# A change to a kernel

A Trainium2 kernel in raw Bass. Each change is traced through the code before it is run; then its result is given, and at the end why.

## The inputs

The reference program's inputs, by name, type and shape:

~~~text
x: float32 [3125, 256]
src: int32 [53125]
dst: int32 [53125]
edge_weight: float32 [53125]
L1_gnn_W_heads: float32 [8, 64, 256]
L1_gnn_b_heads: float32 [8, 64]
L1_gnn_a_heads: float32 [8, 128]
L1_gnn_g_heads: float32 [8, 64]
L1_gnn_beta_heads: float32 [8, 64]
L1_gnn_W_out: float32 [256, 512]
L1_gnn_b_out: float32 [256]
L1_gnn_a_out: float32 [512]
L1_gnn_g_out: float32 [256]
L1_gnn_beta_out: float32 [256]
~~~

## The kernel

This version passes the check below. Parts that the changes do not touch are left out, as marked.

~~~python
import concourse.bass as bass
from concourse import mybir
from contextlib import ExitStack
F32 = mybir.dt.float32
I32 = mybir.dt.int32
BF16 = mybir.dt.bfloat16
FP16 = mybir.dt.float16
U16 = mybir.dt.uint16
ALU = mybir.AluOpType
ACT = mybir.ActivationFunctionType
AX = mybir.AxisListType
P = 128
N = 3125
C = 256
HALF = C // 2
E = 53125
HEADS, D = 8, 64
HD = HEADS * D
T = -(-N // P)
LAST = N - (T - 1) * P
COLS = 420
FULL = E // COLS
TAIL = E - FULL * COLS
GP = 2
GROUPS = (E + T * (GP * P - 1)) // (GP * P)
CHUNKS = GROUPS * GP
QUAD = 4
# ... lines 28 to 30 left out
TILE_AT = 4
ROUNDS = CHUNKS // SLOTS
W1 = HD + HEADS
W2 = C + 1
BATCH = 10
BATCHES = COLS // BATCH
CODE = 1 << 13
ACT_COLS = (3, 4, 4, 4)
CUT = (0, 14 * SLOTS, CHUNKS)
WIDEST = max(CUT[1], CHUNKS - CUT[1])
SPREAD = 52
RING = 2
FIELDS = 5 * P
SLOT_W = BATCH * (FIELDS + WIDEST) // 2
BLOCK = 5
HEAD_BLOCKS = [range(t, min(T, t + 4)) for t in range(0, T, 4)]
EPS = 1e-5
ALPHA = 0.2
GROUP = GP * P
def tiles_done(groups):
    return sum(1 for t in range(T) if (E + (t + 1) * (GROUP - 1)) // GROUP <= groups)
# ... lines 52 to 57 stand in the diff
EARLY = BLOCKS[-3].stop
assert tiles_done(GROUPS) == T and all(1 <= len(b) <= 2 for b in BLOCKS) and len(BLOCKS) < 16
assert CHUNKS % SLOTS == 0 and CHUNKS <= 512 and P * COLS >= E and FULL < P and COLS % BATCH == 0
assert SLOT_W <= 12 * HD and T % BLOCK == 0 and all(c % 2 == 0 for c in CUT)
def build(nc, x, src, dst, edge_weight, W_heads, b_heads, a_heads, g_heads, beta_heads,
          W_out, b_out, a_out, g_out, beta_out, out):
    ctx = ExitStack()
    with ctx:
# ... lines 66 to 70 left out
        bank = [ctx.enter_context(nc.psum_tensor(f"bank{i}", [P, 512], F32)) for i in range(8)]
        turned = [bank[i][:, 0:QUAD * P // 2].bitcast(BF16) for i in range(2)]
        table_a = nc.dram_tensor("table_a", (T * P, HALF), F32, kind="Internal").ap()
        table_b = nc.dram_tensor("table_b", (T * P, HALF), F32, kind="Internal").ap()
# ... lines 75 to 80 left out
        row_i = sb("row_i", [P, 1], I32)
        row_f = sb("row_f", [P, 1])
        ident = sb("ident", [P, P])
        ident_bf = sb("ident_bf", [P, P], BF16)
        before = sb("before", [P, P], BF16)
        pick = sb("pick", [P, T, T], BF16)
        unsplit = sb("unsplit", [P, T], BF16)
        base_split = sb("base_split", [P, COLS], BF16)
        ones = sb("ones", [P, COLS])
# ... lines 90 to 104 left out
        def row_of(n, width=COLS):
            return scratch2[:, n * COLS:n * COLS + width]
        lo_i, tile_no, pos, pos_i = row_of(0).bitcast(I32), row_of(1).bitcast(BF16)[:, 0:COLS], row_of(2), row_of(3).bitcast(I32)
        summed, base = row_of(4)[0:T, :], row_of(3)[0:T, :]
        base_i, base_part = row_of(0).bitcast(I32)[0:T, :], row_of(4).bitcast(I32)[0:T, :]
        mask_now = row_of(5, 2 * COLS).bitcast(BF16).rearrange("p (a c) -> p a c", a=4)
# ... lines 111 to 115 left out
        at = 2 * W1
# ... lines 117 to 130 left out
        nat = {"src": given[:, 0, :].bitcast(I32), "dst": given[:, 1, :].bitcast(I32)}
# ... lines 132 to 139 left out
        chunk = {"S": pairs(7, FP16), "D": pairs(11, FP16)}
        node_coded = {"S": pairs(8, FP16), "D": pairs(12, FP16)}
        row_mid_f = {"S": given[:, 9, :], "D": given[:, 13, :]}
        on_tile = sb("on_tile", [T, T])
        on_row = sb("on_row", [P, T])
        first_col = sb("first_col", [T, 1])
        cap_i = sb("cap_i", [P, T], I32)
        cap = sb("cap", [P, T])
# ... lines 148 to 151 left out
        tile_of = sb("tile_of", [P, 2])
        group_tile = {o: sb(f"group_tile_{o}", [1, TILE_AT + GROUPS], I32) for o in "SD"}
# ... lines 154 to 157 left out
        oh_lane = [ring_field(r, 0) for r in range(RING)]
        oh_w = [[ring_field(r, 1), ring_field(r, 2, FP16)] for r in range(RING)]
        oh_row = [ring_field(r, 3, FP16) for r in range(RING)]
        oh_node = [ring_field(r, 4, FP16) for r in range(RING)]
        s_lo = {o: sb(f"s_lo_{o}", [P, CHUNKS]) for o in "SD"}
        s_idx = {o: sb(f"s_idx_{o}", [P, CHUNKS], I32) for o in "SD"}
        s_w = {o: sb(f"s_w_{o}", [P, CHUNKS]) for o in "SD"}
        rdeg = sb("rdeg", [P, T, 1])
        rows_near = sb("rows_near", [P, SLOTS // 2, W1])
        rows_far = given[:, :, :].rearrange("p a c -> p (a c)")[:, 0:SLOTS // 2 * W1].rearrange("p (a c) -> p a c", c=W1)
        rows0 = rows_near[:, :, :].rearrange("p a c -> p (a c)")[:, 0:SLOTS * (HALF + 1)].rearrange("p (a c) -> p a c", c=HALF + 1)
# ... lines 169 to 175 stand in the diff
            return (rows_near if a < SLOTS // 2 else rows_far)[:, a % (SLOTS // 2):a % (SLOTS // 2) + n, :]
        oh = sb("oh", [P, SLOTS, P])
        oh_flat = oh[:, :, :].rearrange("p a c -> p (a c)")
        wh = oh_flat[:, 0:4 * C].rearrange("p (k c) -> p k c", c=C)
# ... lines 180 to 193 left out
        def exp_block(n, k):
            at = (n % 2 * 4 + k) * HD
            return given[:, :, :].rearrange("p a c -> p (a c)")[:, at:at + HD]
# ... lines 197 to 216 left out
        q_edges = {k: sem(f"q_edges_{k}") for k in ("src", "dst", "w")}
# ... lines 218 to 221 left out
        rows_scaled = sem("rows_scaled")
# ... lines 223 to 230 left out
        counted = sem("counted")
# ... lines 232 to 236 left out
        columns_added = sem("columns_added")
        base_made = sem("base_made")
        placed_in = sem("placed_in")
# ... lines 240 to 243 left out
        edges_sorted = sem("edges_sorted")
# ... lines 245 to 253 left out
        chunks_summed = sem("chunks_summed")
# ... lines 255 to 283 left out
        gained = sem("gained")
        offset_in_psum = sem("offset_in_psum")
        offset_added = sem("offset_added")
        exp_ready = sem("exp_ready")
# ... lines 288 to 294 stand in the diff
            if phase == 0 and step >= CUT[1] // QUAD:
                return 2, "D", 0, batch_after(step - CUT[1] // QUAD)
            return (1, "S", 1, batch_after(step)) if phase == 0 else (3, "D", 1, batch_after(step))
        def tile_numbers(engine, o, at, n):
            return nc.values_load_multi_w_load_instructions(
                group_tile[o][0:1, bass.ds(at, n)], engines=[engine], min_val=0, max_val=T - 1,
                skip_runtime_bounds_check_because="clamped to T - 1 when made")[1]
        block = ctx.enter_context(nc.Block())
        @block.sync
        def _(sp):
            sp.wait_ge(q_pad, 3)
            for k, d, a in (("src", src, nat["src"]), ("dst", dst, nat["dst"]), ("w", edge_weight, nat_w)):
                sp.dma_start(a[0:FULL, :], d[0:FULL * COLS].rearrange("(p c) -> p c", c=COLS)).then_inc(q_edges[k], 16)
                sp.dma_start(a[FULL:FULL + 1, 0:TAIL], d[FULL * COLS:E][None, :]).then_inc(q_edges[k], 16)
            sp.dma_start(wh[:, :, :], W_heads.rearrange("(k q) d f -> (q d) k f", q=2)).then_inc(q_weights, 16)
            sp.wait_ge(q_pad, 4)
            for q in range(2):
                for s in range(2):
                    sp.dma_start(ah[D * q:D * q + D, q + HEADS * s:q + HEADS * s + 18 * 3 + 1:18],
# ... lines 314 to 322 left out
            for table, half in ((table_a, 0), (table_b, 1)):
                sp.dma_start(table.rearrange("(t p) c -> p t c", p=P),
                             work[:, :, half * HALF:(half + 1) * HALF]).then_inc(tab_ab, 16)
            sp.wait_ge(edges_sorted, 4)
# ... lines 327 to 332 left out
            for o, table, width, landed in (("1", table_1, W1, tab_1), ("2", table_2, W2, tab_2)):
                for t in range(T):
                    sp.wait_ge(dense_dve[o], t + 1)
                    sp.dma_start(table[t * P:(t + 1) * P, :], (stage_1 if o == "1" else stage_2)[:, t % 4, 0:width]).then_inc(landed[t % 4], 16)
# ... lines 337 to 343 left out
        def _(pool):
            nc.gpsimd.iota(iota_i[:, :], pattern=[[1, 512]], base=0, channel_multiplier=0).then_inc(iota_made, 1)
            nc.gpsimd.iota(row_i[:, :], pattern=[[0, 1]], base=0, channel_multiplier=1).then_inc(iota_made, 1)
# ... lines 347 to 352 left out
            def gather_layer0(phase, order, table):
                for c in range(CHUNKS):
                    if c in CUT:
                        pool.wait_ge(edges_sorted, phase * 2 + CUT.index(c) + 1)
                    pool.wait_ge(chunks_summed, phase * CHUNKS + c + 1)
                    gather(table, rows0[:, c % SLOTS, 0:HALF], order, c)
            def gather_layer1(o, table, width):
                for c in range(CHUNKS):
                    if c >= SLOTS and o == "1":
                        pool.wait_ge(msg_ready[o], c + 1 - SLOTS)
                    elif c >= SLOTS:
                        pool.wait_ge(sum_ready[o], (c - SLOTS) // GP + 1)
                    gather(table, row_slots(c % SLOTS, 1)[:, 0, 0:width], "S", c)
            linked = [0]
            def link(ins):
                linked[0] += 1
                ins.then_inc(pool_chain, 1)
                pool.wait_ge(pool_chain, linked[0])
# ... lines 371 to 393 left out
            nc.gpsimd.memset(acc["D"], 0.0).then_inc(acc_zeroed, 1)
            gather_layer0(0, "S", table_a)
            gather_layer0(1, "D", table_b)
            def clear(o, t, width):
                n = next(n for n, b in enumerate(BLOCKS if o == "1" else HEAD_BLOCKS) if t in b)
                pool.wait_ge(featT_psum[o], n + 1 if o == "1" else 4 * (n + 1))
                nc.gpsimd.memset(work[:, t, 0:width], 0.0).then_inc(acc_cleared, 1)
# ... lines 401 to 405 left out
            for n in range(HEAD_EARLY, len(HEAD_BLOCKS) + 3):
                if 2 <= n < len(HEAD_BLOCKS) + 2:
                    pool.wait_ge(head_scales, n - 1)
                    for t in HEAD_BLOCKS[n - 2]:
                        y = work[:, t, :].rearrange("p (h d) -> p h d", h=HEADS)
                        nc.gpsimd.tensor_tensor(y, y, head_var[:, t, :].unsqueeze(2).to_broadcast([P, HEADS, D]), ALU.mult).then_inc(head_normed, 1)
                if n < len(HEAD_BLOCKS):
                    pool.wait_ge(head_sum, n + 1)
                    for t in HEAD_BLOCKS[n]:
                        y = work[:, t, :].rearrange("p (h d) -> p h d", h=HEADS)
                        nc.gpsimd.tensor_tensor(y, y, head_mean[:, t, :].unsqueeze(2).to_broadcast([P, HEADS, D]), ALU.subtract).then_inc(centred, 1)
# ... lines 417 to 422 left out
            for t in range(T):
# ... lines 424 to 426 left out
                nc.gpsimd.tensor_tensor(final[:, t % 4, :], work[:, t, 0:C], xs[:, t, :], ALU.add).then_inc(final_ready, 1)
        @block.scalar
        def _(act):
            def place_fields(part, o, b):
                n = part * BATCHES + b
                act.wait_ge(lane_ready, n + 1)
                for j in range(BATCH):
                    c = b * BATCH + j
                    last = nc.scalar.activation(oh_row[n % RING][:, j, :], oh_lane[n % RING][:, j, :], ACT.Copy,
                                                scale=row_mid_f[o][:, c:c + 1])
                    if j < ACT_COLS[part]:
                        last = nc.scalar.activation(oh_node[n % RING][:, j, :], oh_lane[n % RING][:, j, :], ACT.Copy,
                                                    scale=node_f[o][:, c:c + 1])
                last.then_inc(fields_ready, 1)
            def scale_rows(o, phase, q):
                for k in range(QUAD):
                    c, slot = q * QUAD + k, (q * QUAD + k) % SLOTS
                    act.wait_ge(gathered[slot], 16 * (phase * ROUNDS + c // SLOTS + 1))
# ... lines 445 to 485 left out
            for o, phase in (("S", 0), ("D", 1)):
                for q in range(QUADS):
                    scale_rows(o, phase, q)
                    part, po, h, b = part_beside(phase, q)
# ... lines 490 to 505 left out
            def attend(o):
                heads = HEADS if o == "1" else 1
                def one_hots(q, u):
# ... lines 509 to 511 left out
                    for k in range(QUAD):
                        last = nc.scalar.activation(off_by[:, side + k, :], iota_f[:, 0:P], ACT.Abs, scale=-1.0,
                                                    bias=s_lo["S"][:, bass.ds(q * QUAD + k, 1)])
                    last.then_inc(off_made[o], 1)
                    act.wait_ge(off_made[o], q + 1)
                    nc.scalar.activation(oh[:, u % UNROLL * QUAD:(u % UNROLL + 1) * QUAD, :], off_by[:, side:side + QUAD, :], ACT.Relu,
                                         scale=-1.0, bias=ones[:, 0:1]).then_inc(oh_ready[o], 1)
# ... lines 519 to 557 left out
            def head_features(n):
                w = P * len(HEAD_BLOCKS[n])
                for k in range(4):
                    at = 4 * n + k
                    act.wait_ge(featT_psum["2"], at + 1)
                    if n >= 3:
                        act.wait_ge(dense_psum["2"], HEAD_BLOCKS[n - 3].stop)
                    if n >= 2:
                        act.wait_ge(z_made, at - 7)
# ... lines 567 to 570 left out
                    act.wait_ge(relu_made, at + 1)
                    nc.scalar.activation(e, e, ACT.Exp, scale=-1.0).then_inc(exp_made, 1)
            def head_deviations(n):
                a, b = HEAD_BLOCKS[n].start, HEAD_BLOCKS[n].stop
                act.wait_ge(head_vars, n + 1)
                nc.scalar.activation(head_var[:, a:b, :], head_var[:, a:b, :], ACT.Sqrt, bias=eps[:, :], scale=1.0 / D).then_inc(head_std, 1)
# ... lines 577 to 591 left out
                nc.scalar.activation(rstd[:, a:b], mv[:, a:b, 1], ACT.Sqrt, bias=eps[:, :]).then_inc(std_ready, 1)
            for t in range(T):
                elu_exponential(t)
        @block.tensor
        def _(pe):
            def count_columns(n, t, mask):
                pe.wait_ge(masked, n * T + t + 1)
                nc.tensor.matmul(bank[6][0:T, 0:COLS], pick[:, t, :], mask, start=(t == 0), stop=(t == T - 1)).then_inc(counted, 1)
            def tile_totals(n):
                pe.wait_ge(columns_added, n + 1)
                nc.tensor.matmul(bank[6][:, COLS:COLS + T], summed[:, COLS - 1:COLS].to_broadcast([T, P]), ident[0:T, 0:T],
                                 start=True, stop=True).then_inc(offsets, 1)
            def rank_tile(n, t, mask):
                if t == 0:
                    pe.wait_ge(base_made, n + 1)
                if n == 1:
                    pe.wait_ge(masked, 2 * T + t + 1)
                if t >= len(rank_banks[n]):
                    pe.wait_ge(placed_in, n * T + t + 1 - len(rank_banks[n]))
                to = rank_banks[n][t % len(rank_banks[n])][:, 0:COLS]
                nc.tensor.matmul(to, before[:, :], mask, start=True, stop=False)
                nc.tensor.matmul(to, unsplit[:, t:t + 1].to_broadcast([P, P]), base_split[:, :], start=False, stop=True).then_inc(ranked, 1)
            def tile_row(n):
# ... lines 615 to 621 stand in the diff
            for t in range(T):
                count_columns(0, t, in_tile[:, t, :])
            tile_totals(0)
            pe.wait_ge(q_weights, 16 * 9)
            for k in range(4):
                for m in range(2):
                    nc.tensor.transpose(bank[m][:, k * P:(k + 1) * P], wh[:, k, m * P:(m + 1) * P], ident[:, :])
            for k in range(2):
                for m in range(4):
                    b = bank[2 + m // 2][:, (m % 2) * C + k * P:(m % 2) * C + (k + 1) * P]
                    nc.tensor.transpose(b, wo[:, k, m * P:(m + 1) * P], ident[:, :])
# ... lines 633 to 640 left out
            for k in range(4):
                nc.tensor.matmul(bank[5][:, 0:16], bh_col[:, k:k + 1].to_broadcast([P, P]), ah[:, k * 16:(k + 1) * 16],
                                 start=(k == 0), stop=(k == 3))
            for k in range(2):
                last = nc.tensor.matmul(bank[5][:, 16:18], bo_col[:, k:k + 1].to_broadcast([P, P]), ao[:, k:k + 3:2],
                                        start=(k == 0), stop=(k == 1))
            last.then_inc(pe_chain, 1)
            def place(part, h, b):
                n, at, to = part * BATCHES + b, CUT[h], CUT[h + 1]
                if b == 0 and part >= 2:
                    pe.wait_ge(edges_sorted, part - 1)
                pe.wait_ge(col_ready, n + 1)
                pe.wait_ge(fields_ready, n + 1)
                for j in range(BATCH):
                    start, stop = b == 0 and j == 0, b == BATCHES - 1 and j == BATCH - 1
                    chunks = oh_chunk[n % RING][:, j, 0:to - at]
                    for f, w_bank in enumerate((bank[0], bank[7])):
                        nc.tensor.matmul(w_bank[:, at:to], oh_w[n % RING][f][:, j, :], chunks, start=start, stop=stop)
                    nc.tensor.matmul(bank[1][:, at:to], oh_node[n % RING][:, j, :], chunks, start=start, stop=stop)
                    last = nc.tensor.matmul(bank[2][:, at:to], oh_row[n % RING][:, j, :], chunks, start=start, stop=stop)
                last.then_inc(col_free, 1)
            def sum_rows(o, phase, q):
                pe.wait_ge(oh_ready[o], q + 1)
                for k in range(QUAD):
                    c = q * QUAD + k
                    g, slot = c // GP, c % SLOTS
                    if k == 0:
                        pe.wait_ge(sum_free[o], g + QUAD // GP)
                    pe.wait_ge(rows_scaled, phase * CHUNKS + c + 1)
                    nc.tensor.matmul(sum0(g), oh[:, slot, :], rows0[:, slot, :],
                                     start=(k % GP == 0), stop=(k % GP == GP - 1)).then_inc(chunks_summed, 1)
            for t in range(T):
                if t == 2:
                    pe.wait_ge(w_evac, 1)
# ... lines 675 to 689 stand in the diff
                    at = (t - BLOCKS[n].start) * C
                    if t >= 2:
                        pe.wait_ge(dense_dve["1"], t - 1)
                    for k in range(2):
                        nc.tensor.matmul(bank[2 + t % 2][:, 0:HD], featT[:, n % 2, at + k * P:at + (k + 1) * P], whT[:, k, :],
                                         start=(k == 0), stop=(k == 1))
                    for k in range(2):
                        last = nc.tensor.matmul(scores1(t), featT[:, n % 2, at + k * P:at + (k + 1) * P], ahT[:, k, :],
                                                start=(k == 0), stop=(k == 1))
                    last.then_inc(dense_psum["1"], 1)
            def block_transposes(n):
# ... lines 701 to 703 left out
                for t in BLOCKS[n]:
                    at = (t - BLOCKS[n].start) * C
                    for k in range(2):
                        last = nc.tensor.transpose(bank[0][:, at + k * P:at + (k + 1) * P], norm[:, t, k * P:(k + 1) * P], ident[:, :])
                last.then_inc(featT_psum["1"], 1)
            def beside_rows(q):
                n = q - FIRST - 4
                if 0 <= n - 1 < len(BLOCKS):
                    block_dense(n - 1)
                if 0 <= n < len(BLOCKS):
# ... lines 714 to 719 stand in the diff
                        place(part, h, b)
                    if phase:
                        beside_rows(q)
            for q in range(QUADS, QUADS + 5):
                beside_rows(q)
            def head_transposes(n):
                pe.wait_ge(head_normed, HEAD_BLOCKS[n].stop)
                for k in range(4):
                    if n >= 1:
                        pe.wait_ge(featT_ready["2"], 4 * (n - 1) + k + 1)
                    for t in HEAD_BLOCKS[n]:
                        j = t - HEAD_BLOCKS[n].start
                        last = nc.tensor.transpose(bank[k][:, j * P:(j + 1) * P], work[:, t, k * P:(k + 1) * P], ident[:, :])
                    last.then_inc(featT_psum["2"], 1)
            def head_dense(n):
                pe.wait_ge(z_made, 4 * n + 4)
                for t in HEAD_BLOCKS[n]:
# ... lines 737 to 739 left out
                    for k in range(4):
                        last = nc.tensor.matmul(bank[4 + t % 4][:, 0:C + 2], z_block(n, k)[:, j * P:(j + 1) * P], woT[:, k, :],
                                                start=(k == 0), stop=(k == 3))
                    last.then_inc(dense_psum["2"], 1)
# ... lines 744 to 749 left out
            def attend(o):
                heads, width = (HEADS, HD) if o == "1" else (1, C)
                def transposed(q, u):
                    pe.wait_ge(oh_ready[o], q + 1)
                    for k in range(QUAD):
                        upper = oh[:, u % UNROLL * QUAD + k, :].bitcast(BF16)[:, 1:2 * P:2]
                        last = nc.tensor.transpose(turned[u % 2][:, k * P:(k + 1) * P], upper, ident_bf[:, :])
                    last.then_inc(ohT_psum[o], 1)
                def source_scores(q, u, tiles):
# ... lines 759 to 761 left out
                    for k in range(QUAD):
                        for f in range(3):
                            last = nc.tensor.matmul(bank[2 + u % 2][:, k * heads:(k + 1) * heads], ohT[:, u % 2, k * P:(k + 1) * P],
                                                    s_parts[:, f, bass.ds(tiles[k // 2], 1), 0:heads].rearrange("p t h -> p (t h)"),
                                                    start=(f == 0), stop=(f == 2))
                    last.then_inc(ssrc_ready[o], 1)
                def sums(q, u):
                    for k in range(QUAD):
                        if k % GP == 0:
                            pe.wait_ge(sum_free[o], q * 2 + (k // GP + 1))
# ... lines 772 to 783 left out
                    tiles = tile_numbers(mybir.EngineType.PE, "S", i * (2 * UNROLL) + (TILE_AT + 2), n)
# ... lines 785 to 793 left out
                source_scores(0, 0, tile_numbers(mybir.EngineType.PE, "S", TILE_AT, 2))
# ... lines 795 to 804 left out
        def _(dve):
            v = nc.vector
            linked = [0]
            def link(ins):
                linked[0] += 1
                ins.then_inc(dve_chain, 1)
                dve.wait_ge(dve_chain, linked[0])
            v.memset(nat["src"][:, :], T * P).then_inc(q_pad, 1)
            v.memset(nat["dst"][:, :], T * P).then_inc(q_pad, 1)
# ... lines 814 to 837 left out
            link(v.tensor_copy(unsplit[32:64, :], ident[32:64, 32:32 + T]))
            dve.sem_inc(consts_made, 1)
            dve.sem_inc(chunks_summed, SLOTS)
            dve.sem_inc(col_free, RING)
# ... lines 842 to 846 left out
            def tile_moments(t, before):
                dve.wait_ge(stats_ready, t + (before + 1))
                v.bn_aggr(mv[:, t, :], stats[:, t, :]).then_inc(moments_ready, 1)
            def scales(n, a, b):
                dve.wait_ge(std_ready, n + 1)
                link(v.reciprocal(rstd[:, a:b], rstd[:, a:b]))
                v.scalar_tensor_tensor(out=nbias[:, a:b], in0=mv[:, a:b, 0], scalar=-1.0, in1=rstd[:, a:b],
                                       op0=ALU.mult, op1=ALU.mult).then_inc(nb_ready, 1)
# ... lines 855 to 859 left out
            def weight_bits():
                w = nat_w.bitcast(I32)
                v.tensor_scalar(w_low, w, (1 << 12) - 1, None, ALU.bitwise_and)
                v.tensor_scalar(w_mid, w, 12, 15, ALU.logical_shift_right, ALU.bitwise_and)
            def index_bits(key):
                v.tensor_scalar(row_bits, key, P - 1, 4, ALU.bitwise_and, ALU.logical_shift_left).then_inc(bits_made, 1)
            def mask_tile(t, mask):
                v.tensor_scalar(mask, tile_no, float(t), None, ALU.is_equal).then_inc(masked, 1)
            def add_columns(n):
                dve.wait_ge(counted, T * (n + 1))
                v.tensor_tensor_scan(summed, ones[0:T, :], bank[6][0:T, 0:COLS], 0.0, ALU.mult, ALU.add).then_inc(columns_added, 1)
            def first_positions(n):
                dve.wait_ge(offsets, n + 1)
                link(v.tensor_scalar(cap[:, :], bank[6][:, COLS:COLS + T], float(GP * P - 1), None, ALU.add))
                link(v.tensor_copy(cap_i[:, :], cap[:, :]))
                link(v.tensor_scalar(cap_i[:, :], cap_i[:, :], 8, None, ALU.logical_shift_right))
                link(v.tensor_copy(cap[:, :], cap_i[:, :]))
                link(v.tensor_tensor_scan(cap_sum[:, :], ones[:, 0:T], cap[:, :], 0.0, ALU.mult, ALU.add))
                link(v.tensor_sub(first[:, :], cap_sum[:, :], cap[:, :]))
                link(v.scalar_tensor_tensor(out=on_tile[:, :], in0=first[0:T, :], scalar=float(GP * P), in1=ident[0:T, 0:T],
                                            op0=ALU.mult, op1=ALU.mult))
                link(v.tensor_reduce(first_col[:, :], on_tile[:, :], AX.X, ALU.add))
                dve.wait_ge(columns_added, n + 1)
                link(v.scalar_tensor_tensor(out=base, in0=summed, scalar=first_col[:, :], in1=bank[6][0:T, 0:COLS],
                                            op0=ALU.add, op1=ALU.subtract))
                link(v.tensor_copy(base_i, base))
                v.tensor_scalar(base_part, base_i, 8, None, ALU.logical_shift_right)
                link(v.tensor_scalar(base.bitcast(I32), base_i, 255, None, ALU.bitwise_and))
                v.tensor_copy(base_split[0:T, :], base_part)
                link(v.tensor_copy(base_split[32:32 + T, :], base.bitcast(I32)))
                dve.sem_inc(base_made, 1)
                link(v.tensor_scalar(pos[:, :], iota_f[:, 0:COLS], pad_at[:, :], None, ALU.add))
            def set_positions(n, t, mask):
                dve.wait_ge(ranked, n * T + t + 1)
                if t > 0:
                    dve.wait_ge(placed_in, n * T + t)
                v.copy_predicated(pos[:, :], mask.bitcast(U16), rank_banks[n][t % len(rank_banks[n])][:, 0:COLS]).then_inc(placed_in, 1)
            def group_tiles(n):
                for j in range(2):
                    link(v.tensor_scalar(on_row[:, :], cap_sum[:, :], group_no[:, j:j + 1], 0.0, ALU.is_le, ALU.add,
                                         accum_out=tile_of[:, j:j + 1]))
                v.tensor_scalar(tile_of[:, :], tile_of[:, :], float(T - 1), None, ALU.min).then_inc(tiles_found, 1)
            def chunks_and_lanes(o, n):
                dve.wait_ge(placed_in, (n + 1) * T)
                link(v.tensor_copy(pos_i[:, :], pos[:, :]))
                link(v.tensor_scalar(lo_i[:, :], pos_i[:, :], P - 1, None, ALU.bitwise_and))
                link(v.tensor_copy(lane[o], lo_i[:, :].unsqueeze(2).to_broadcast([P, COLS, 2])))
# ... lines 907 to 913 stand in the diff
                def two(a):
                    return a.rearrange("p j (c two) -> p j c two", two=2)
                def along(a, w, skip=0):
                    return a[:, b * BATCH + skip:(b + 1) * BATCH, :].unsqueeze(2).to_broadcast([P, BATCH - skip, w // 2, 2])
                def across(a, w):
                    return a.rearrange("p (c two) -> p c two", two=2).unsqueeze(1).to_broadcast([P, BATCH, w // 2, 2])
                dve.wait_ge(col_free, n + 1)
                v.tensor_tensor(two(oh_lane[slot]), across(iota_lane[:, :], P), along(lane[o], P), ALU.is_equal).then_inc(lane_ready, 1)
                v.tensor_tensor(two(oh_chunk[slot][:, :, 0:width]), across(iota_chunk[:, CUT[h]:CUT[h + 1]], width),
                                along(chunk[o], width), ALU.is_equal)
                dve.wait_ge(lane_ready, n + 1)
                for f in range(2):
                    v.tensor_tensor(two(oh_w[slot][f]), two(oh_lane[slot]), along(w_coded[f], P), ALU.mult)
                skip = ACT_COLS[part]
                v.tensor_tensor(two(oh_node[slot][:, skip:, :]), two(oh_lane[slot][:, skip:, :]), along(node_coded[o], P, skip),
                                ALU.mult).then_inc(col_ready, 1)
            def merge(part, o, h):
                at, to = CUT[h], CUT[h + 1]
                high, low, node, row = [a[:, at:to].bitcast(I32) for a in (bank[0], bank[7], bank[1], bank[2])]
                s_bits, s_mid = s_odd[:, 0:to - at].bitcast(I32), s_node[:, 0:to - at].bitcast(I32)
                dve.wait_ge(col_free, RING + (part + 1) * BATCHES)
                v.tensor_scalar(s_idx[o][:, at:to], node, 13, (1 << 12) - 1, ALU.logical_shift_right, ALU.bitwise_and)
                link(v.tensor_scalar(s_mid, row, 17, 255, ALU.logical_shift_right, ALU.bitwise_and))
                v.tensor_scalar(s_bits, row, 1, 15 << 12, ALU.logical_shift_right, ALU.bitwise_and)
                link(v.tensor_scalar(s_lo[o][:, at:to], s_mid, -1.0, None, ALU.add))
                link(v.tensor_scalar(s_mid, low, 13, (1 << 12) - 1, ALU.logical_shift_right, ALU.bitwise_and))
                link(v.tensor_tensor(s_bits, s_bits, s_mid, ALU.bitwise_or))
                link(v.tensor_tensor(s_w[o][:, at:to].bitcast(I32), s_bits, high, ALU.bitwise_or))
                dve.sem_inc(edges_sorted, 1)
            def one_hots(o, phase, q):
                dve.wait_ge(chunks_summed, phase * CHUNKS + q * QUAD + QUAD)
                v.tensor_tensor(oh[:, q * QUAD % SLOTS:q * QUAD % SLOTS + QUAD, :],
                                (iota_f[:, 0:P] if phase and q >= FIRST else iota_sum).unsqueeze(1).to_broadcast([P, QUAD, P]),
                                s_lo[o][:, q * QUAD:(q + 1) * QUAD].unsqueeze(2).to_broadcast([P, QUAD, P]),
# ... lines 948 to 952 left out
            def add_sums(o, phase, q, tiles):
                dve.wait_ge(chunks_summed, SLOTS + phase * CHUNKS + QUAD * (q + 1))
# ... lines 955 to 957 left out
            def layer0(o, phase, between):
                one_hots(o, phase, 0)
                for q in range(QUADS + 2):
                    if q % 4 == 0:
                        tiles = tile_numbers(mybir.EngineType.DVE, o, TILE_AT + 2 * q - 4, min(8, GROUPS + 4 - 2 * q))
                    if q + 1 < QUADS:
                        one_hots(o, phase, q + 1)
                    if q >= 2:
                        add_sums(o, phase, q - 2, tiles[q % 4 * 2:q % 4 * 2 + 2])
                    part, po, h, b = part_beside(phase, q)
                    if b is not None:
                        place_batch(part, po, h, b)
                        if b == BATCHES - 1:
                            merge(part, po, h)
                    between(q)
            def degrees(o, a, b):
                link(v.tensor_tensor(rdeg[:, a:b, :], acc[o][:, a:b, HALF:HALF + 1], ones[:, a:b].unsqueeze(2), ALU.max))
                link(v.reciprocal(rdeg[:, a:b, :], rdeg[:, a:b, :]))
            def add_means(o, half, a, b):
                mean = acc[o][:, a:b, 0:HALF]
                link(v.tensor_tensor(mean, mean, rdeg[:, a:b, :].to_broadcast([P, b - a, HALF]), ALU.mult))
                link(v.tensor_tensor(half[:, a:b, :], half[:, a:b, :], mean, ALU.add))
            dve.wait_ge(q_edges["src"], 32)
            split_key(nat["src"])
            for t in range(T):
                mask_tile(t, in_tile[:, t, :])
            add_columns(0)
            dve.wait_ge(q_edges["dst"], 32)
            dve.wait_ge(q_edges["w"], 32)
            weight_bits()
            index_bits(nat["src"])
            first_positions(0)
            group_tiles(0)
            for t in range(T):
                set_positions(0, t, in_tile[:, t, :])
            chunks_and_lanes("S", 0)
            split_key(nat["dst"])
            dve.wait_ge(q_x, 32)
            dve.wait_ge(fields_made, 1)
            dve.wait_ge(w_evac, 1)
            v.tensor_copy(iota_sum, iota_f[:, 0:P])
            link(v.tensor_copy(pairs_kept, pairs_made[:, :]))
# ... lines 1000 to 1031 stand in the diff
                if t >= 4:
                    dve.wait_ge(landed[t % 4], 16 * (t // 4))
                psum = bank[2 + t % 2] if o == "1" else bank[4 + t % 4]
                to = (stage_1 if o == "1" else stage_2)[:, t % 4, :]
                v.tensor_tensor(to[:, 0:width], psum[:, 0:width], bias[o], ALU.add)
                s = scores1(t) if o == "1" else psum[:, width:width + 2]
                b_s = bah if o == "1" else bao
                v.tensor_tensor(s_src[:, t, :], s[:, 0:ns], b_s[:, 0:ns], ALU.add)
                v.tensor_tensor(to[:, width:width + ns], s[:, ns:2 * ns], b_s[:, ns:2 * ns], ALU.add).then_inc(dense_dve[o], 1)
            def block_means(n):
                for t in BLOCKS[n]:
                    last = v.scalar_tensor_tensor(out=xs[:, t, HALF:C], in0=acc["D"][:, t, 0:HALF], scalar=rdeg[:, t, :],
                                                  in1=xs[:, t, HALF:C], op0=ALU.mult, op1=ALU.add)
                link(last)
            def block_rows(n):
                a, b = BLOCKS[n].start, BLOCKS[n].stop
                dve.wait_ge(sum_free["D"], SUMS0 + 2 * (FIRST + n + 1))
                degrees("D", a, b)
# ... lines 1050 to 1052 left out
                for t in BLOCKS[n]:
                    tile_moments(t, T)
            def beside_rows(q):
                if q == 56:
                    dve.wait_ge(sum_free["S"], GROUPS + SUMS0)
                    degrees("S", 0, T)
# ... lines 1059 to 1074 left out
            def beside_sums(q):
                n = q - FIRST - 2
                if 0 <= n - 1 < len(BLOCKS):
                    for t in BLOCKS[n - 1]:
                        dve.wait_ge(moments_ready, 2 * T + t + 1)
                        v.scalar_tensor_tensor(out=work[:, t, 0:C], in0=work[:, t, 0:C], scalar=mv[:, t, 0:1], in1=go[:, :],
                                               op0=ALU.subtract, op1=ALU.mult).then_inc(gained, 1)
# ... lines 1082 to 1089 left out
            def head_sums(tiles):
                for t in tiles:
                    last = v.tensor_reduce(head_mean[:, t, :], per_head(work[:, t, :]), AX.X, ALU.add)
                link(last)
            def head_means(n):
                a, b = HEAD_BLOCKS[n].start, HEAD_BLOCKS[n].stop
                v.tensor_scalar(head_mean[:, a:b, :], head_mean[:, a:b, :], 1.0 / D, None, ALU.mult).then_inc(head_sum, 1)
            def head_centre(n, tiles):
                dve.wait_ge(head_sum, n + 1)
                for t in tiles:
                    v.tensor_tensor(per_head(work[:, t, :]), per_head(work[:, t, :]),
                                    head_mean[:, t, :].unsqueeze(2).to_broadcast([P, HEADS, D]), ALU.subtract).then_inc(centred, 1)
            def head_squares(tiles):
                for t in tiles:
                    dve.wait_ge(squared, t + 1)
                    v.tensor_reduce(head_var[:, t, :], per_head(square_of(t)), AX.X, ALU.add).then_inc(square_used, 1)
# ... lines 1106 to 1121 left out
            def attend(o):
                heads, width = (HEADS, HD) if o == "1" else (1, C)
                acc = work[:, :, 0:width]
                dve.sem_inc(sum_free[o], 4)
                part, rest = [s_parts[:, f, :, 0:heads] for f in range(3)], [r[:, :, 0:heads] for r in s_rest]
# ... lines 1127 to 1131 left out
                v.tensor_copy(part[2], rest[1]).then_inc(s_split, 1)
                def scores(i, q, u):
# ... lines 1134 to 1138 left out
                    v.tensor_tensor(score[:, u % 2, 0:n].rearrange("p (k h) -> p k h", h=heads),
                                    bank[2 + u % 2][:, 0:n].rearrange("p (k h) -> p k h", h=heads),
                                    row_slots(u % UNROLL * QUAD, QUAD)[:, :, width:width + heads], ALU.add).then_inc(z_ready[o], 1)
                    dve.wait_ge(z_ready[o], q + 1)
                    v.scalar_tensor_tensor(out=lrelu[:, u % 2, 0:n], in0=score[:, u % 2, 0:n], scalar=ALPHA,
                                           in1=score[:, u % 2, 0:n], op0=ALU.mult, op1=ALU.max).then_inc(lrelu_ready[o], 1)
                def messages(q, u):
                    dve.wait_ge(e_ready[o], q + 1)
                    for k in range(QUAD):
                        row = row_slots(u * QUAD + k, 1)[:, 0, 0:width]
# ... lines 1149 to 1161 left out
                    tiles = tile_numbers(mybir.EngineType.DVE, "S", i * (2 * UNROLL) + (TILE_AT - 2), 2 * UNROLL)
# ... lines 1163 to 1178 left out
                add_groups(QUADS - 1, UNROLL - 1, tile_numbers(mybir.EngineType.DVE, "S", TILE_AT + GROUPS - 2, 2))
            v.tensor_scalar(cols_neg, cols, -1.0, None, ALU.mult).then_inc(cols_made, 1)
# ... lines 1181 to 1183 left out
            dve.wait_ge(sum_free["1"], GROUPS + 4)
# ... lines 1185 to 1188 left out
            def head_elu(n):
                w = P * len(HEAD_BLOCKS[n])
                for k in range(4):
                    dve.wait_ge(exp_made, 4 * n + k + 1)
                    z = z_block(n, k)[:, 0:w]
                    v.scalar_tensor_tensor(out=z, in0=exp_block(n, k)[:, 0:w], scalar=-1.0, in1=z, op0=ALU.add, op1=ALU.max).then_inc(z_made, 1)
# ... lines 1195 to 1212 left out
            dve.wait_ge(sum_free["2"], GROUPS + 4)
            def finish(t):
                dve.wait_ge(exp_ready, t + 1)
                y = work[:, t, 0:C]
                v.scalar_tensor_tensor(out=y, in0=neg_exp[t % 4], scalar=-1.0, in1=y, op0=ALU.add, op1=ALU.max).then_inc(z_done, 1)
# ... lines 1218 to 1220 left out
            for n, a, b in ((0, 0, EARLY), (1, EARLY, T)):
                dve.wait_ge(std_ready, 2 + len(BLOCKS) + n)
                link(v.reciprocal(rstd[:, a:b], rstd[:, a:b]))
                for t in range(a, b):
                    dve.wait_ge(gained, t + 1)
                    y = work[:, t, 0:C]
                    v.scalar_tensor_tensor(out=y, in0=y, scalar=rstd[:, t:t + 1], in1=offset_row, op0=ALU.mult, op1=ALU.add).then_inc(offset_added, 1)
# ... lines 1228 to 1247 left out
~~~

## The check

Each version is built for the chip and then run in the instruction-level simulator with its race detector on. The run must end, and the outputs must be finite and agree with the reference within bounds. A version can fail by a data race, a semaphore race, a deadlock, NaN or inf, wrong values, a read of memory that it has not written, or a refusal by the build. The simulator fills memory that was never written with NaN and refuses most reads of bytes that still belong to an earlier tile.

## Change 1, to the kernel above

~~~diff
--- before.py
+++ after.py
@@ -52,6 +52,9 @@
 FIRST = next(q for q in range(QUADS) if tiles_done(2 * q + 2))
 BLOCKS = [range(tiles_done(2 * q), tiles_done(2 * q + 2)) for q in range(FIRST, QUADS)]
 SUMS0 = 6
+COUNTED_AT = (T + 1) // 2 + 1
+RANK_AT = COUNTED_AT + 3
+assert RANK_AT + T < CUT[1] // QUAD - 4
 HEAD_EARLY = 2
 HEAD_AT = [next(q for q in range(QUADS) if tiles_done(2 * q + 2) >= HEAD_BLOCKS[n].stop) + 1 for n in range(HEAD_EARLY)]
 assert HEAD_AT[-1] + 6 < QUADS
@@ -169,7 +172,7 @@
         chunk_rows = rows_near[:, :, :].rearrange("p a c -> p (a c)")[:, SLOTS * (HALF + 1):SLOTS * (HALF + 1) + BATCH * WIDEST // 2]
         oh_chunk = [a.bitcast(BF16).rearrange("p (j c) -> p j c", c=WIDEST) for a in (scratch[:, BATCH * FIELDS // 2:SLOT_W], chunk_rows)]
         def sum0(g):
-            return bank[4 + g // 2 % 3][:, g % 2 * (HALF + 1):(g % 2 + 1) * (HALF + 1)]
+            return bank[4 + g // 3 % 2][:, g % 3 * (HALF + 1):(g % 3 + 1) * (HALF + 1)]
         def scores1(t):
             return bank[7 if t % 2 else 1][:, 0:2 * HEADS]
         def row_slots(a, n):
@@ -288,7 +291,8 @@
         z_done = sem("z_done")
         final_ready = sem("final_ready")
         q_out = [sem(f"q_out{i}") for i in range(4)]
-        rank_banks = (bank[6:8] + bank[4:6], bank[4:7])
+        rank_banks = (bank[6:8] + bank[4:6], bank[6:7])
+        row_bank = (bank[5], bank[6])
         def batch_after(step):
             return (step + 1) * BATCHES // SPREAD - 1 if step < SPREAD and (step + 1) * BATCHES // SPREAD > step * BATCHES // SPREAD else None
         def part_beside(phase, step):
@@ -615,7 +619,7 @@
                 pe.wait_ge(tiles_found, n + 1)
                 pe.wait_ge(placed_in, (n + 1) * T)
                 for j in range(2):
-                    last = nc.tensor.matmul(bank[5][0:1, j * P:(j + 1) * P], tile_of[:, j:j + 1], ident[:, :],
+                    last = nc.tensor.matmul(row_bank[n][0:1, j * P:(j + 1) * P], tile_of[:, j:j + 1], ident[:, :],
                                             start=True, stop=True)
                 last.then_inc(tiles_in_row, 1)
             pe.wait_ge(consts_made, 1)
@@ -675,15 +679,16 @@
                 rank_tile(0, t, in_tile[:, t, :])
             tile_row(0)
             for b in range(BATCHES):
-                for t in range(2 * b, min(T, 2 * b + 2)):
+                place(0, 0, b)
+            def ranks_beside(q):
+                for t in range(2 * (q - 1), min(T, 2 * q)) if q >= 1 else ():
                     count_columns(1, t, mask_now[:, t % 4, :])
-                if b == 14:
+                if q == COUNTED_AT + 1:
                     tile_totals(1)
-                for t in range(2 * (b - 16), min(T, 2 * (b - 15))) if b >= 16 else ():
-                    rank_tile(1, t, mask_now[:, t % 4, :])
-                if b == 31:
+                if 0 <= q - RANK_AT < T:
+                    rank_tile(1, q - RANK_AT, mask_now[:, (q - RANK_AT) % 4, :])
+                if q == RANK_AT + T:
                     tile_row(1)
-                place(0, 0, b)
             def block_dense(n):
                 pe.wait_ge(featT_ready["1"], n + 1)
                 for t in BLOCKS[n]:
@@ -714,6 +719,8 @@
                     block_transposes(n)
             for o, phase in (("S", 0), ("D", 1)):
                 for q in range(QUADS):
+                    if phase == 0:
+                        ranks_beside(q)
                     sum_rows(o, phase, q)
                     part, po, h, b = part_beside(phase, q)
                     if b is not None:
@@ -907,7 +914,7 @@
                 link(v.tensor_scalar(lo_i[:, :], pos_i[:, :], 7, None, ALU.logical_shift_right))
                 link(v.tensor_copy(chunk[o], lo_i[:, :].unsqueeze(2).to_broadcast([P, COLS, 2])))
                 dve.wait_ge(tiles_in_row, n + 1)
-                v.tensor_copy(group_tile[o][0:1, TILE_AT:], bank[5][0:1, 0:GROUPS])
+                v.tensor_copy(group_tile[o][0:1, TILE_AT:], row_bank[n][0:1, 0:GROUPS])
             def place_batch(part, o, h, b):
                 n, width = part * BATCHES + b, CUT[h + 1] - CUT[h]
                 slot = n % RING
@@ -1000,32 +1007,37 @@
             for b in range(BATCHES):
                 for t in range(2 * b, min(T, 2 * b + 2)):
                     tile_statistics(t)
+                for t in range(max(0, 2 * b - 2), min(T, 2 * b)):
+                    tile_moments(t, 0)
+                if b == 14:
+                    index_bits(nat["dst"])
+                if b == 15:
+                    scales(0, 0, T)
+                place_batch(0, "S", 0, b)
+            merge(0, "S", 0)
+            def ranks_beside(q):
+                for t in range(2 * q, min(T, 2 * q + 2)):
                     if t >= 4:
                         dve.wait_ge(counted, T + t - 3)
                     mask_tile(t, mask_now[:, t % 4, :])
-                for t in range(max(0, 2 * b - 2), min(T, 2 * b)):
-                    tile_moments(t, 0)
-                if b == 14:
+                if q == COUNTED_AT:
                     add_columns(1)
-                    index_bits(nat["dst"])
-                if b == 15:
-                    scales(0, 0, T)
-                if b == 16:
+                if q == COUNTED_AT + 1:
                     first_positions(1)
                     group_tiles(1)
-                for t in range(2 * (b - 17), min(T, 2 * (b - 16))) if b >= 17 else ():
+                t = q - RANK_AT
+                if 0 <= t < T:
                     set_positions(1, t, mask_now[:, t % 4, :])
-                for t in range(2 * (b - 16), min(T, 2 * (b - 15))) if b >= 16 else ():
-                    if t >= 4:
-                        dve.wait_ge(placed_in, T + t - 3)
-                    mask_tile(t, mask_now[:, t % 4, :])
-                place_batch(0, "S", 0, b)
-            chunks_and_lanes("D", 1)
-            merge(0, "S", 0)
+                if 0 <= t + 1 < T:
+                    if t + 1 >= 4:
+                        dve.wait_ge(placed_in, T + t - 2)
+                    mask_tile(t + 1, mask_now[:, (t + 1) % 4, :])
+                if t == T:
+                    chunks_and_lanes("D", 1)
             dve.wait_ge(acc_zeroed, T // BLOCK)
             dve.wait_ge(pe_chain, 1)
             dve.wait_ge(fields_made, 2)
-            layer0("S", 0, lambda q: None)
+            layer0("S", 0, ranks_beside)
             dve.wait_ge(acc_zeroed, T // BLOCK + 1)
             def dense(o, width, ns, s_src, landed, t):
                 dve.wait_ge(dense_psum[o], t + 1)
~~~

### Trace

1. Hunks in order.
- Constants: `COUNTED_AT` = 14, `RANK_AT` = 17 (T = 25), and one new assert.
- `sum0(g)`: banks 4, 5, 6 with two slots each become banks 4, 5 with three slots each.
- `rank_banks[1]` shrinks to bank 6 alone; `row_bank` = (bank 5, bank 6).
- `tile_row` writes `row_bank[n]`.
- PE: `count_columns(1)`, `tile_totals(1)`, `rank_tile(1)`, `tile_row(1)` move into `ranks_beside(q)`, called before `sum_rows` in phase 0.
- DVE: `chunks_and_lanes` reads `row_bank[n]`.
- DVE: masks, `add_columns(1)`, `first_positions(1)`, `set_positions(1)` and `chunks_and_lanes("D", 1)` move into `between(q)` of `layer0("S", 0, ...)`.

2. The assert. GROUPS = (53125 + 25·255) // 256 = 232, so CHUNKS = 464 and QUADS is 116 by its use. SLOTS is defined in lines left out. It must divide 464. `CUT[1]` = 14·SLOTS must stay below 464. `oh_flat[:, 0:4 * C]` needs SLOTS ≥ 8.
- `rows0` plus `chunk_rows` must fit `rows_near`. With SLOTS = 8, WIDEST = 352: 8·129 + 1760 = 2792 > 4·520 = 2080, too large.
- With SLOTS = 16, WIDEST = 240: 2064 + 1200 = 3264 ≤ 4160, which fits.
- SLOTS = 29 is not a multiple of QUAD, which the `oh[:, q * QUAD % SLOTS:...]` slice needs.

So SLOTS = 16, `CUT[1] // QUAD` = 56, and the assert reads 42 < 52. It holds.

3. Space of the new `sum0`. Three slots of 129 columns end at column 387 ≤ 512, inside one bank.

4. Bank of each group.
- Old: g 0,1 → bank 4; g 2,3 → bank 5; g 4,5 → bank 6. Quad q holds g = 2q and 2q+1, so each quad owns one whole bank.
- New: g 0,1,2 → bank 4; g 3,4,5 → bank 5; g 6,7,8 → bank 4.
- By quad: quad 0 uses bank 4 (columns 0:258). Quad 1 uses bank 4 (g 2, columns 258:387) and bank 5 (g 3). Quad 2 uses bank 5 (g 4, 5). Quad 3 uses bank 4 again.

5. Writers and readers of `sum0`. PE writes at `nc.tensor.matmul(sum0(g), ...)` behind `pe.wait_ge(sum_free[o], g + QUAD // GP)`, taken at k = 0, so quad q waits for `sum_free` ≥ 2q + 2. The reader is `add_sums`, behind `dve.wait_ge(chunks_summed, SLOTS + phase * CHUNKS + QUAD * (q + 1))`. Its body is left out. The printed waits `sum_free["S"], GROUPS + SUMS0` and `SUMS0 + 2 * (FIRST + n + 1)` show a start value of 6 and one increment per group added.
- Quads 0, 1, 2 need 2, 4, 6: met at once.
- Quad 3 needs 8, that is, quad 0 added.
- In general quad q needs quads up to q − 3 added.

6. Slot reuse. Group g and g + 6 share bytes in both layouts, and the wait of step 5 covers that distance. No byte is overwritten before it is read.

7. Can DVE read a bank while PE writes other columns of it? `layer0` calls `add_sums(o, phase, q - 2, ...)` in trip q, after `one_hots(o, phase, q + 1)`. That call waits for `chunks_summed` ≥ 4q + 8, which is 16 + 4(q − 2): quads up to q − 3 are finished.
- Trip 2: `add_sums(0)` waits for 16 + 4 = 20, so quad 0 is finished, and reads g 0, 1 in bank 4.
- PE quad 1 writes g 2 into bank 4, all 128 partitions. Its waits are `oh_ready` ≥ 2 (made in DVE trip 0), `sum_free` ≥ 4 (met from the start) and `rows_scaled`.
- DVE before `add_sums(0)`: `one_hots(3)` needs 16, met from the start. `place_batch` in trips 0 and 1: `batch_after(0)` is None, `batch_after(1)` = 0, n = 42, `col_free` ≥ 43, met by part 0 (2 + 42). The masks of t = 0..3 have no wait. `merge` does not occur.

Nothing makes the read of g 0, 1 wait for quad 1's write of g 2, and nothing makes that write wait for the read. In the old layout quad 1 wrote bank 5, so the pair did not exist.

8. Middle trips, where other waits could give an order by accident. At trip q, `place_batch` waits `col_free` ≥ n + 1, that is, PE's batch n − 2, issued about two or three steps earlier. In trip q − 1 that reaches PE's place after quad q − 3 or q − 4, short of quad q − 1. `counted, T + t - 3` in `ranks_beside(q − 1)` with t = 2q − 1 needs the count of tile 2q − 5, issued at PE step q − 2, before `sum_rows(q − 2)`. From q = 18, `set_positions` in trip q − 1 waits on the rank made at PE step q − 1, before `sum_rows(q − 1)`; it orders only quad q − 2. So, except in the trip after a `merge`, `add_sums(q − 2)` stays unordered with quad q − 1. Example, trip 3: it reads g 2 (bank 4) and g 3 (bank 5), while quad 2 writes g 4, 5 in bank 5. Trip 116: quad 114 reads g 228, 229 in bank 4 while quad 115 writes g 230 in bank 4. The Trainium skill, page "PSUM — Partial Sum Buffer", states that two engines on one bank and quadrant collide even at disjoint columns, and that the guard must be by bank, not by address. This is a PSUM bank conflict.

9. Written-bits. `start=True` for g 2 clears the bits of bank 4, not its data; g 0 and g 1 are closed groups by then, and each group's two matmuls are consecutive. Values survive.

10. Bank 6 in phase 0.
- `count_columns(1, 0)` at PE q = 1 follows `tile_row(0)`, which waited `placed_in` ≥ T.
- `add_columns(1)` at DVE q = 14 waits `counted` ≥ 50; the last count is at PE q = 13.
- `tile_totals(1)` at q = 15 waits `columns_added` ≥ 2.
- `rank_tile(1, 0)` waits `base_made` ≥ 2, after the linked reads of bank 6.
- Each later rank waits `placed_in` ≥ T + t, so the single bank alternates strictly.
- `tile_row(1)` waits `placed_in` ≥ 50, and the copy waits `tiles_in_row` ≥ 2.

Bank 6 is ordered throughout.

11. Deadlock. PE q = 15 needs DVE trip 14's `between`, which needs PE quad 12 and the counts of q = 13. `rank_tile(1, t)` at q = 17 + t needs mask 2T + t + 1 and `placed_in`, both from DVE trip q − 1. DVE trip q needs PE step q's rank, issued ahead of `sum_rows(q)`. The `masked` count runs 25, 50, then 51 at q = 16. No cycle appears.

12. Mask slots. The first rank mask (q = 16) reuses slot 0 after `counted` ≥ 50; later ones wait `placed_in, T + t - 2`. `chunks_and_lanes("D", 1)` at q = 42 precedes the first D batch at step 56 or later. Whether `scratch2` or `given` rows 11 to 13 alias buffers live in phase 0 is decided in lines left out.

13. Weighing. Build checks, bank 6 and the wait cycles close. The open fault is the unordered pair of step 7, a VectorE read of bank 4 against a TensorE write to the same bank, recurring in two trips of three. An actual overlap depends on timing, but PE runs its quads back to back as rows arrive, and there are over a hundred such pairs. The forecast is a data race by PSUM bank conflict, first at `add_sums(0)` against quad 1.

Verdict before the run: it fails with a data race (chance of passing: 22 in 100).

### Result

The version failed with a data race.

~~~text
PsumBankConflict: PSUM bank conflict (core 0): DVE READ(bank4) and the earlier PE WRITE(bank4) both use PSUM bank 4, partitions 0-31, and nothing orders them: the earlier instruction is PE instruction #1803 and engine DVE is only synchronized with PE instructions through #1800.
Prior Instruction I-17492 :  PE Matmult wait:S[rows_scaled]>=5 out=[dt.float32@bank4_set+258:[[512, 128], [1, 129]]] in=[dt.float32@rows_near_set+516:[[4160, 128], [1, 129]], dt.float32@oh_set+512:[[2048, 128], [1, 128]]] start_tensor_calc=True stop_tensor_calc=False tile_size=(128, 128) tile_position=(0, 0)  update:S[chunks_summed]++1
Current Instruction I-43121 : DVE TensorTensor out=[dt.float32@work_set:R[DVE_tmp_43128][[12800, 128], [1, 129]]] in=[dt.float32@work_set:R[DVE_tmp_43128][[12800, 128], [1, 129]], dt.float32@bank4_set:[[512, 128], [1, 129]]] op=AluOpType.add  update:S[sum_free_S]++1
~~~

## Trying a fix

Step 7 found it: PE #1803, waiting for `rows_scaled` 5, is chunk 4, g 2 at bank4+258; DVE reads g 0 and knows PE only through #1800. Each quad needs one whole bank; with two banks, quad q must wait until quad q − 2 is added.

~~~diff
--- before.py
+++ after.py
@@ -173,5 +173,5 @@
         oh_chunk = [a.bitcast(BF16).rearrange("p (j c) -> p j c", c=WIDEST) for a in (scratch[:, BATCH * FIELDS // 2:SLOT_W], chunk_rows)]
         def sum0(g):
-            return bank[4 + g // 3 % 2][:, g % 3 * (HALF + 1):(g % 3 + 1) * (HALF + 1)]
+            return bank[4 + g // 2 % 2][:, g % 2 * (HALF + 1):(g % 2 + 1) * (HALF + 1)]
         def scores1(t):
             return bank[7 if t % 2 else 1][:, 0:2 * HEADS]
@@ -670,5 +670,5 @@
                     g, slot = c // GP, c % SLOTS
                     if k == 0:
-                        pe.wait_ge(sum_free[o], g + QUAD // GP)
+                        pe.wait_ge(sum_free[o], g + 2 * QUAD // GP)
                     pe.wait_ge(rows_scaled, phase * CHUNKS + c + 1)
                     nc.tensor.matmul(sum0(g), oh[:, slot, :], rows0[:, slot, :],
~~~

Quads alternate between banks 4 and 5. With six initial counts, quad q waits for 2q + 4, so quad q − 2 has been read before its bank is rewritten. `add_sums(q - 2)` comes before `between(q)`, and the printed phase 0 waits close no cycle. The new risk is a deadlock in phase 1: a left-out DVE wait in trip q on PE step q + 1 would now hang, though the printed block offsets make that unlikely. Chance of passing: 80 in 100.

The patched version passed the check.

The run confirms that the conflict is gone and that no deadlock appeared, a risk the forecast weighed by guessing at left-out phase 1 waits; the patched version was not run on a chip. The patch cures the fault: with two banks, the stricter wait is needed. It gives up the three-slot packing and one quad of TensorE's lead over the adds; ranking keeps bank 6. Neither hunk was tested alone.

## Why change 1 failed

The Trainium skill, page "PSUM — Partial Sum Buffer", decides it: two engines on one bank and quadrant collide even at disjoint columns, so the guard goes by bank and quadrant, not by address. These matmuls write all 128 partitions, so here a guard by bank comes to the same. Before the change `g // 2 % 3` gave each quad a bank, and the wait held its next writer until its sums were added. By the same page, a chip raises `PSUM_COLLISION` and the reader mostly gets wrong data whenever the accesses overlap in time.

The trace in hindsight. Step 7 decided it, on step 4's bank map.

False steps:

- Step 12, "later ones wait": the rank masks of tiles 1 to 3 take no `placed_in` wait, since the code asks for `t + 1 >= 4`. They reuse slots 1 to 3 safely because `counted` ≥ 50 was already awaited.

- Step 13, "two trips of three": this counts neighbouring quads only. Quad 2 (bank 5) is safe against quad 3 (bank 4), but quad 4 writes g 9 into bank 5 and waits only for `sum_free` ≥ 10, quad 1 added, so quad 2's add is unordered with it. All three positions of a quad in the six-group cycle conflict.

Steps 2 and 5 inferred left-out lines. The patched version keeps the moved ranking and passed, so neither step 12's aliasing doubt nor the wait cycles of step 11 showed a fault in the check.

To carry over. When a ring of PSUM slots is repacked into fewer banks, list the banks of each batch and check that the waits order any two engines' accesses to the same bank and quadrant, not only to the same columns. Here the waits count in quads of two groups, so three slots per bank make neighbouring quads share a bank. With fewer banks, the wait for a free bank has to reach closer to the current quad.
